# A change to a kernel

A Trainium2 kernel in raw Bass. Each change is traced through the code before it is run; then its result is given, and at the end why.

## The inputs

From the reference program:

~~~python
kernel_name = 'mk_conv_preact_d2_conv_nchw128_4916a9'
~~~

The reference program's inputs, by name, type and shape:

~~~text
x: float32 [8, 128, 256, 256]
L0_conv_w_c1: float32 [128, 512]
L0_conv_b_c1: float32 [128]
L0_conv_bn1_g: float32 [128]
L0_conv_bn1_b: float32 [128]
L0_conv_dw_w: float32 [128, 1, 3, 3]
L0_conv_dw_b: float32 [128]
L0_conv_gn_g: float32 [128]
L0_conv_gn_b: float32 [128]
L0_conv_pw1_w: float32 [128, 128]
L0_conv_pw1_b: float32 [128]
L0_conv_pw2_w: float32 [128, 128]
L0_conv_pw2_b: float32 [128]
L0_conv_w_c2: float32 [512, 128]
L0_conv_b_c2: float32 [512]
L0_conv_bn2_g: float32 [512]
L0_conv_bn2_b: float32 [512]
L1_conv_kernel: float32 [4, 4]
~~~

## The kernel

This version passes the check below. Parts that the changes do not touch are left out, as marked.

~~~python
import numpy as np
import concourse.bass as bass
from concourse import mybir
from contextlib import ExitStack
F32 = mybir.dt.float32
F32R = mybir.dt.float32r
BF16 = mybir.dt.bfloat16
ALU = mybir.AluOpType
ACT = mybir.ActivationFunctionType
AX = mybir.AxisListType
B, C, H, W = 8, 128, 256, 256
HW = H * W
H2, W2 = H // 2, W // 2
HW2 = H2 * W2
GRP = 4
NG = C // GRP
EPS = 1e-5
BANK = 512
TAPS = 9
BN_W = 6
V_BC1, V_BN1G, V_BN1B, V_DWB, V_GNG, V_GNB, V_PW1B, V_PW2B = range(8)
V_BC2, V_BN2G, V_BN2B, V_DWW = 8, 12, 16, 20
V_ALL = V_DWW + TAPS
K_ID = 0
# ... lines 25 to 30 left out
K_QM = K_M48 + 48
K_ALL = K_QM + C // 16
# ... lines 33 to 41 left out
    for kh in range(4):
# ... lines 43 to 45 left out
    for kh in range(4):
# ... lines 47 to 53 left out
    def __init__(self, engine, semaphore, base=0):
        self.engine, self.semaphore, self.base, self.n = engine, semaphore, base, 0
    def link(self, instruction):
        self.n += 1
        instruction.then_inc(self.semaphore, 1)
        self.engine.wait_ge(self.semaphore, self.base + self.n)
def build(nc, x, vec, wc1, pw1, pw2, wc2, kern, halo_k, const, out):
    z_d = nc.dram_tensor("z_scratch", (C, B, HW2), F32, kind="Internal").ap()
    u_d = nc.dram_tensor("u_scratch", (C, B, HW2), F32, kind="Internal").ap()
    y_d = nc.dram_tensor("y_scratch", (B, C, H, W), F32, kind="Internal").ap()
    with ExitStack() as keep:
        def sbk(name, shape, dt=F32):
            return keep.enter_context(nc.sbuf_tensor(name, shape, dt))
        V = sbk("vectors", [128, V_ALL])
        KR = sbk("blur_taps", [128, 16])
        neg_half = sbk("neg_half", [128, NG])
# ... lines 70 to 73 left out
        sem = lambda name: keep.enter_context(nc.semaphore(name))
# ... lines 75 to 77 left out
        K = sbk("constants", [128, K_ALL])
        n128 = sbk("mean_over_channels", [128, 128])
        quarter = sbk("quarter", [128, 128])
        gram = sbk("gram", [128, C + 1])
        keepers.update(K=K, n128=n128, quarter=quarter, gram=gram)
# ... lines 83 to 89 left out
        keepers.update(bn2_a=bn2_a, bn2_d=bn2_d, ll_sum=ll_sum, y_sq=y_sq, nm_b=nm_b, rs_b=rs_b)
# ... lines 91 to 94 left out
STR = 4
AGAIN = CH1 - RES
ZP = 6
# ... lines 98 to 114 left out
STREAM = [item for item in numbered(LOAD_ORDER) if item[0] != "a"]
# ... lines 116 to 118 left out
def phase_conv1(nc, kp, x, vec, wc1, kern, halo_k, const, z_d):
    V = kp["V"]
    CW = ROWS1 * W
    ZW = CW // 4
    with ExitStack() as ctx:
        sb = lambda name, shape, dt=F32: ctx.enter_context(nc.sbuf_tensor(name, shape, dt))
        ps = lambda name, shape: ctx.enter_context(nc.psum_tensor(name, shape, F32))
        sem = kp["sem"]
# ... lines 127 to 143 left out
        small = ps("small1", [128, 4])
# ... lines 145 to 155 left out
        s_rs = sem("rstd_ready")
# ... lines 157 to 163 left out
        zv = z_d.rearrange("c b n -> b c n")
        block = ctx.enter_context(nc.Block())
        def wait_loaded(engine, b, kind, i, last):
# ... lines 167 to 172 left out
            else:
                at = STREAM_AT[(kind, i)]
                batch = b if kind == "r" else b - 1
                engine.wait_ge(s_flow[at % STR], batch * (FILLS * 16) + (FILLS0 + at // STR + 1) * 16)
        @block.sync
        def _(sp):
            for dst, src in ((g4[:], const[:, K_G4:K_G4 + C]), (V[:], vec), (w_sub, wc1), (kp["KR"][:], kern)):
                sp.dma_start(dst, src).then_inc(s_const, 16)
            def fetch(b, kind, i, slot):
                dst, done = (home[:, i, :], s_home[i]) if kind == "a" else (flow[:, slot, :], s_flow[slot])
                c0 = chunk_of(kind, i) * CW
                sp.dma_start(dst, xv[bass.ds(b, 1), :, c0:c0 + CW].rearrange("b c n -> c (b n)")).then_inc(done, 16)
            def wait_taken(b, less, kind, i):
                if kind == "s":
                    sp.wait_ge(s_stat, b * CH1 - less * CH1 + COUNT_AT[(kind, i)] + 1)
                else:
                    sp.wait_ge(s_conv, b * CH1 - less * CH1 + CONV_AT[(kind, i)] + 1)
# ... lines 190 to 194 left out
            def body(b, first):
                nxt = b + 1
                now = nxt - 1
                for kind, i in numbered(LOAD_ORDER):
# ... lines 199 to 204 left out
                    if at >= STR:
                        before = STREAM[at - STR]
                        wait_taken(into, less - (before[0] == "s"), *before)
                    elif first:
                        wait_taken(into, less, *flowing[at - STR])
                    else:
                        before = STREAM[at - STR]
                        wait_taken(into, less + (before[0] != "s"), *before)
                    fetch(into, kind, i, at % STR)
            body(0, True)
            with sp.Fori(1, B - 1) as b:
                body(b, False)
            for i in range(AGAIN):
                if i >= STR:
                    wait_taken(B - 1, 0, "r", i - STR)
                else:
                    before = STREAM[i - STR]
                    wait_taken(B - 1, before[0] != "s", *before)
                fetch(B - 1, "r", i, i % STR)
        @block.gpsimd
        def _(pool):
            pool.memset(kp["neg_half"][:], -0.5).then_inc(s_set, 1)
            pool.wait_ge(s_set, 1)
            with pool.Fori(0, B) as b:
                pool.wait_ge(s_ve, b + 1)
                nc.gpsimd.tensor_tensor(rs[:], ve[:], kp["neg_half"][:, 0:1], ALU.pow).then_inc(s_rs, 1)
        @block.vector
        def _(dve):
            dve.wait_ge(s_const, 16 * 4)
            pair = w_sub.rearrange("p (a b) o -> p a b o", b=2)
            nc.vector.tensor_tensor(t_ab[:, 0:2, :], pair[:, :, 0, :], pair[:, :, 1, :], ALU.add).then_inc(s_prep, 1)
# ... lines 236 to 239 left out
            nc.vector.tensor_tensor(wp[:, :, 0, :], tp[:, :, 0, :], tp[:, :, 1, :], ALU.add).then_inc(s_prep, 1)
            nc.vector.tensor_tensor(wp[:, :, 1, :], tp[:, :, 0, :], tp[:, :, 1, :], ALU.subtract).then_inc(s_prep, 1)
            dve.wait_ge(s_prep, 4)
            nc.vector.tensor_scalar(w_ph[:], w_ph[:], 0.5, None, ALU.mult).then_inc(s_prep, 1)
            dve.wait_ge(s_prep, 5)
            def count(b, q, prologue):
# ... lines 246 to 252 left out
                for k in range(CW // BANK):
                    piece = (home if kind == "a" else flow)[:, at, k * BANK:(k + 1) * BANK]
                    ins = nc.vector.bn_stats(stats[:, q * (CW // BANK) + k, :], piece)
                ins.then_inc(s_stat, 1)
            def fold(b):
# ... lines 258 to 263 left out
                ch.link(nc.vector.tensor_copy(kp["x_gmean"][:, bass.ds(b, 1)], small[:, 0:1]))
                ch.link(nc.vector.tensor_copy(kp["x_cmean"][:, bass.ds(b, 1)], mv[:, 0:1]))
                ch.link(nc.vector.tensor_tensor(d[:], mv[:, 0:1], small[:, 0:1], ALU.subtract))
                ch.link(nc.vector.scalar_tensor_tensor(d[:], d[:], d[:], mv[:, 1:2], ALU.mult, ALU.add))
                ch.link(nc.vector.tensor_copy(negb[:], small[:, 0:1]))
                nc.vector.tensor_copy(mv[:, 1:2], d[:]).then_inc(s_mv, 1)
                dve.wait_ge(s_avg, b * 2 + 2)
                nc.vector.tensor_scalar(ve[:], small[:, 1:2], EPS, None, ALU.add).then_inc(s_ve, 1)
                dve.wait_ge(s_rs, b + 1)
                nc.vector.tensor_scalar(w_f[:], w_ph[:], rs[:], None, ALU.mult).then_inc(s_fold, 1)
                dve.wait_ge(s_bmm, b + 1)
                dve.wait_ge(s_sq, b * CH1 + ZP)
                nc.vector.tensor_scalar(bias[:], small[:, 2:3], -1.0, None, ALU.mult).then_inc(s_bias, 1)
                assert ch.n == LINKS1
            for q in range(CH1):
                count(0, q, True)
            with dve.Fori(0, B - 1) as b:
                fold(b)
                for q in range(CH1):
                    count(b + 1, q, False)
            fold(B - 1)
        @block.tensor
        def _(pe):
            pe.wait_ge(s_const, 16 * 4)
            def body(b, last):
                pe.wait_ge(s_mv, b * 2 + 1)
                nc.tensor.matmul(small[:, 0:1], g4[:], mv[:, 0:1], start=True, stop=True).then_inc(s_avg, 1)
                pe.wait_ge(s_mv, b * 2 + 2)
                nc.tensor.matmul(small[:, 1:2], g4[:], mv[:, 1:2], start=True, stop=True).then_inc(s_avg, 1)
                pe.wait_ge(s_fold, b + 1)
                for p in range(4):
                    ins = nc.tensor.matmul(small[:, 2:3], w_f[:, p, :], negb[:], start=(p == 0), stop=(p == 3))
                ins.then_inc(s_bmm, 1)
                for q, (kind, i) in enumerate(CONVS):
                    wait_loaded(pe, b, kind, i, last)
                    pe.wait_ge(s_sq, b * CH1 + max(q, ZP - 1) + 1)
                    at = i if kind == "a" else (i if last else STREAM_AT[(kind, i)]) % STR
                    chunk = (home if kind == "a" else flow)[:, at, :]
                    px = chunk.rearrange("c (i a j e) -> c a e i j", a=2, e=2, j=W2)
                    for half in range(ZW // BANK):
                        rows = slice(half * 4, half * 4 + 4)
                        for p in range(4):
                            ins = nc.tensor.matmul(zp[q % ZP][:, half * BANK:(half + 1) * BANK],
                                                   w_f[:, p, :], px[:, p // 2, p % 2, rows, :],
                                                   start=(p == 0), stop=(p == 3))
                    ins.then_inc(s_conv, 1)
# ... lines 310 to 313 left out
        def _(act):
            act.sem_inc(s_sq, ZP)
            for i in range(ZT):
                act.sem_inc(s_zst[i], 16)
            with act.Fori(0, B) as b:
                act.wait_ge(s_bias, b + 1)
                for q, (kind, i) in enumerate(CONVS):
                    act.wait_ge(s_conv, b * CH1 + q + 1)
                    act.wait_ge(s_zst[q % ZT], b * 16 * (CH1 // ZT) + 16 * (q // ZT + 1))
                    nc.scalar.activation(zt[:, q % ZT, :], zp[q % ZP][:], ACT.Identity, bias=bias[:],
                                         accum_out=kp["z_sum"][:, bass.ds(b * CH1 + q, 1)]).then_inc(s_evac, 1)
                    act.wait_ge(s_evac, b * CH1 + q + 1)
                    nc.scalar.activation(zp[q % ZP][:], zp[q % ZP][:], ACT.Square, bias=bias[:],
                                         accum_out=kp["z_sq"][:, bass.ds(b * CH1 + q, 1)]).then_inc(s_sq, 1)
                    chunk = chunk_of(kind, i)
                    act.dma_start(zv[bass.ds(b, 1), :, chunk * ZW:(chunk + 1) * ZW].rearrange("b c n -> c (b n)"),
# ... lines 330 to 354 stand in the diff
    with ExitStack() as ctx:
# ... lines 356 to 385 stand in the diff
        s_fill = sem("gap_rows_zeroed")
        s_lk = sem("vector_link2")
        s_lk_tap = sem("tap_link")
        s_lk_ln = sem("layer_norm_link")
# ... lines 390 to 397 stand in the diff
        s_oo = sem("depthwise_complete")
        s_o = sem("o_stats_done")
        s_lnm = sem("ln_columns_ready")
        s_lna = sem("ln_average_ready")
        s_ln = sem("pw1_folded_ready")
        s_lnb = sem("pw1_bias_product")
        s_b1 = sem("pw1_bias_ready")
        s_p1 = sem("pw1_ready")
        s_g1 = sem("gelu1_ready")
        s_p2 = sem("pw2_ready")
# ... lines 408 to 500 stand in the diff
            lk = Chain(dve, s_lk)
            lk.link(nc.vector.memset(gram[:], 0.0))
            lk.link(nc.vector.reduce_sum(t[:, 0:1], kp["z_sum"][:], AX.X))
            lk.link(nc.vector.reduce_sum(t[:, 1:2], kp["z_sq"][:], AX.X))
            lk.link(nc.vector.tensor_scalar(t[:, 0:2], t[:, 0:2], 1.0 / N, None, ALU.mult))
            lk.link(nc.vector.tensor_tensor(t[:, 4:5], t[:, 0:1], t[:, 0:1], ALU.mult))
            lk.link(nc.vector.tensor_tensor(t[:, 4:5], t[:, 1:2], t[:, 4:5], ALU.subtract))
            nc.vector.tensor_scalar(t[:, 2:3], t[:, 4:5], EPS, None, ALU.add).then_inc(s_pow, 1)
            lk.link(nc.vector.tensor_tensor(t[:, 5:6], t[:, 0:1], V[:, V_BC1:V_BC1 + 1], ALU.add))
            lk.link(nc.vector.tensor_tensor(t[:, 6:7], V[:, V_BC1:V_BC1 + 1], t[:, 5:6], ALU.subtract))
            dve.wait_ge(s_rs, 1)
            lk.link(nc.vector.tensor_tensor(bn1_a[:], t[:, 3:4], V[:, V_BN1G:V_BN1G + 1], ALU.mult))
# ... lines 513 to 548 stand in the diff
                nc.vector.scalar_tensor_tensor(t[:, 1:2], t[:, 0:1], t[:, 0:1], mv[:, 1:2],
# ... lines 550 to 561 stand in the diff
                nc.vector.scalar_tensor_tensor(t[:, 7:8], t[:, 8:9], t[:, 6:7], V[:, V_GNB:V_GNB + 1],
# ... lines 563 to 672 stand in the diff
                b = l // STEPS
                act.wait_ge(s_p1, l + 1)
                if l >= 2:
                    act.wait_ge(s_p2, l - 1)
# ... lines 677 to 706 stand in the diff
XW = ROWS3 * W
XS = 4
US = 4
YS = 8
KS = 4
AHEAD3 = 2
LAG_SPLIT = 3
LAG_BLUR = 4
LAG_LOAD = AHEAD3 + 1
LAG_STORE = AHEAD3 + LAG_BLUR + 1
LAG_SEAM = LAG_STORE + 2
PADW = W + 4
QUAD = 4
NQ = NG // QUAD
# ... lines 721 to 726 left out
def phase_tail(nc, kp, wc2, x, u_d, y_d, out):
    K, V, neg_half, gram, quarter = kp["K"], kp["V"], kp["neg_half"], kp["gram"], kp["quarter"]
# ... lines 729 to 731 left out
    with ExitStack() as ctx:
        sb = lambda name, shape, dt=F32: ctx.enter_context(nc.sbuf_tensor(name, shape, dt))
        ps = lambda name, shape: ctx.enter_context(nc.psum_tensor(name, shape, F32))
        sem = kp["sem"]
# ... lines 736 to 743 left out
        u_t = sb("u_in", [128, US, UW])
# ... lines 745 to 771 left out
        cv = [ps(f"conv2_psum{s}", [128, BANK]) for s in range(4)]
        bl = [ps(f"blur_psum{t}", [128, GRP, W]) for t in range(2)]
        small = cv[2]
        s_w = sem("conv2_weights_loaded")
# ... lines 776 to 779 left out
        s_rs = sem("rstd_ready3")
# ... lines 781 to 783 left out
        s_u = [sem(f"u_in_loaded{i}") for i in range(US)]
# ... lines 785 to 814 left out
        uv = u_d.rearrange("c b n -> b c n")
# ... lines 816 to 819 left out
        def phases(engine, body):
            body(0, FIRST)
            body(1, SECOND)
            with engine.Fori(2, B) as b:
# ... lines 824 to 827 left out
        def _(sp):
            sp.dma_start(w[:], wc2).then_inc(s_w, 16)
            def load_unit(b, k):
                sp.wait_ge(s_sq, b * UNITS + k + 1)
                sp.dma_start(u_t[:, k % US, :],
                             uv[bass.ds(b, 1), :, k * UW:(k + 1) * UW].rearrange("b c n -> c (b n)")
                             ).then_inc(s_u[k % US], 16)
                sp.wait_ge(s_yst[k % XS], b * (16 * UNITS // XS) + 16 * (k // XS) + 16)
                sp.dma_start(x_t[:, k % XS, :],
                             xv[bass.ds(b, 1), :, k * XW:(k + 1) * XW].rearrange("b c n -> c (b n)")
                             ).then_inc(s_x[k % XS], 16)
            def load_group(b, k):
                g = k - LAG_LOAD
                n = group_at(b, MIDDLE, k, LAG_LOAD)
                if g == 0:
                    for i in range(XS):
                        sp.wait_ge(s_yst[i], b * (16 * UNITS // XS) + 16)
                    sp.sem_inc(s_whole, 1)
                slot = g % YS
                sp.wait_ge(s_st[slot], b * (32 * NG // YS) - 32 * NG // YS + 32 * (g // YS) + 32)
                for t in range(2):
                    sp.dma_start(y_t[:, slot, t], yr[bass.ds(n * GRP, GRP), t * 128:(t + 1) * 128, :].rearrange(
                        "c p w -> p c w")).then_inc(s_in[slot], 16)
                if g % QUAD == 0:
                    q = g // QUAD
                    sp.wait_ge(s_sc, b * NQ - NQ + q + 1)
                    sp.dma_start(seam_t[:, q % 2, :], yr[bass.ds(n * GRP, 16), 125:131, :]).then_inc(s_sin[q % 2], 16)
                    sp.wait_ge(s_sst[q % KS], b * (16 * NQ // KS) - 16 * NQ // KS + 16 * (q // KS) + 16)
                    sp.dma_start(keep_t[:, q % KS, :], yr[bass.ds(n * GRP, 16), 127:130, :]).then_inc(s_sin[q % 2], 16)
# ... lines 857 to 887 left out
        def _(pool):
# ... lines 889 to 896 left out
            def rests(b, phase, k):
# ... lines 898 to 904 left out
                for t in range(2):
                    part = slice(t * GRP, (t + 1) * GRP)
# ... lines 907 to 922 left out
        def _(dve):
# ... lines 924 to 943 left out
            for kw in range(4):
                for kh in range(4):
                    for to, first, cols in ((band, K_TM, 128), (sband, K_SM, 48)):
                        rows = 96 if to is sband else 128
# ... lines 948 to 966 left out
            def pairs(b, k):
                for p in range(2):
                    dve.wait_ge(s_ge, b * (4 * UNITS) + 4 * k + 2 * p + 2 + 4)
                    for m, op in enumerate((ALU.add, ALU.subtract)):
                        ins = nc.vector.tensor_tensor(sums_t[:, 2 * m + p, :], g_t[:, k % 2, p, :], cv[2 * p + 1][:], op)
                    ins.then_inc(s_s1, 1)
            def quads(b, k):
# ... lines 974 to 976 left out
                for e, op in enumerate((ALU.add, ALU.subtract)):
                    ins = nc.vector.tensor_tensor(dv[:, :, e], sv[:, :, 0], sv[:, :, 1], op)
# ... lines 979 to 998 left out
            def body(b, phase):
# ... lines 1000 to 1002 left out
                for k in range(LAG_BLUR if phase == END else UNITS):
# ... lines 1004 to 1016 left out
                    if done and k == 2:
                        dve.wait_ge(s_grs, b)
                        dve.wait_ge(s_gl, b * LINKS_GN)
                        for j, col in enumerate((9, 8)):
                            nc.vector.tensor_scalar(spread[:, j, :], K[:, K_GM:K_GM + NG], st[:, col:col + 1],
                                                    None, ALU.mult)
                            ins = nc.vector.tensor_scalar(spread_s[:, j, :], K[:, K_QM:K_QM + NQ], st[:, col:col + 1],
# ... lines 1024 to 1241 left out
        taps = a(L1_conv_kernel)[::-1, ::-1]
        rows = np.zeros((128, 4), np.float32)
# ... lines 1244 to 1272 left out
~~~

## The check

Each version is built for the chip and then run in the instruction-level simulator with its race detector on. The run must end, and the outputs must be finite and agree with the reference within bounds. A version can fail by a data race, a semaphore race, a deadlock, NaN or inf, wrong values, a read of memory that it has not written, or a refusal by the build. The simulator fills memory that was never written with NaN and refuses most reads of bytes that still belong to an earlier tile. The race detector takes semaphore waits and drains, with what follows from them, as order. Queue order serves between TensorE's matmuls and transposes, except in the row-tile case below; on another engine it does not order a compute instruction's write after an earlier compute instruction's read, whatever the distance. It also counts as data races, when nothing orders them, two engines on one PSUM bank and 32-partition quadrant, reads included; two matmuls from different row tiles of one tiling mode into one bank and quadrant; and two Pool instructions in which different Q7 cores both read or both write the same 16 partitions, the cores being counted from each operand's start partition. A wait on an engine's compute instruction covers its earlier compute instructions. Most reads of SBUF or PSUM bytes last written under another tensor's name are refused, padding included.

## Change 1, to the kernel above

~~~diff
--- before.py
+++ after.py
@@ -330,25 +330,36 @@
                                   zt[:, q % ZT, :]).then_inc(s_zst[q % ZT], 16)
             for i in range(ZT):
                 act.wait_ge(s_zst[i], 16 + 16 * B * CH1 // ZT)
-R2 = BANK // W2
+R2 = 8
+UNIT2 = R2 * W2
+HALF = BANK
 STEPS = H2 // R2
 ALL2 = B * STEPS
-PE_TAPS = 2
-ACT_TAPS = 3
-DVE_TAPS = TAPS - PE_TAPS - ACT_TAPS
-BEHIND = 7
-LEAVE = STEPS + BEHIND
-BLOCKS = STEPS + 1 + BEHIND + 1
-O_SLOTS = STEPS + BEHIND - 3
-LAG_Z = 1
-LAG_TR = 1
-LAG_EVAC = 2
-LAG_GRAM = 3
-LAG_DW = 3
-LAG_TAPS = 4
-LAG_LAST = 3
-LAG_STATS = 5
-AHEAD = 2
+HALVES = 2 * STEPS
+RING = 6
+O_SLOTS = 19
+PR_SLOTS = 6
+LOADED = 3
+LEAVE = 21
+ALONE = LEAVE - 2
+LAG_TAPS = 2
+LAG_STATS = 3
+LAG_COLUMNS = LAG_STATS - 1
+LAG_NORM = LAG_COLUMNS + 1
+LAG_BIAS = LAG_NORM + 1
+FIRST_TAPS = (3, 3, 3)
+STEADY_TAPS = (1, 4, 4)
+PE_MOST = max(FIRST_TAPS[0], STEADY_TAPS[0])
+def split_of(e):
+    return FIRST_TAPS if e < ALONE else STEADY_TAPS
+DVE_BEFORE = [0]
+ACT_BEFORE = [0]
+ADD_BEFORE = [0]
+for unit in range(ALL2):
+    DVE_BEFORE.append(DVE_BEFORE[-1] + split_of(unit)[1])
+    ACT_BEFORE.append(ACT_BEFORE[-1] + split_of(unit)[2])
+    ADD_BEFORE.append(ADD_BEFORE[-1] + split_of(unit)[2] - 1)
+PRODUCTS = [(e, n) for e in range(ALL2) for n in range(split_of(e)[2])]
 def phase_mix(nc, kp, pw1, pw2, const, z_d, u_d):
     K, V, n128, neg_half = kp["K"], kp["V"], kp["n128"], kp["neg_half"]
     gram = kp["gram"]
@@ -356,30 +367,30 @@
         sb = lambda name, shape, dt=F32: ctx.enter_context(nc.sbuf_tensor(name, shape, dt))
         ps = lambda name, shape: ctx.enter_context(nc.psum_tensor(name, shape, F32))
         sem = kp["sem"]
-        plane = sb("h_ring", [128, 4 * BLOCKS + 2, W2 + 2])
-        o_buf = sb("depthwise_out", [128, O_SLOTS, BANK])
-        z_in = sb("z_in", [128, 4, BANK])
-        diag = sb("tap_diagonals", [128, PE_TAPS, C])
+        ring = sb("h_ring", [128, R2 * RING + 2, W2 + 2])
+        o_buf = sb("depthwise_out", [128, O_SLOTS, UNIT2])
+        z_in = sb("z_in", [128, LOADED, UNIT2])
+        h_in = sb("h_in", [128, LOADED, UNIT2])
+        diag = sb("tap_diagonals", [128, PE_MOST, C])
         w1 = sb("pw1_weights", [128, C])
         w1f = sb("pw1_folded", [128, 2, C])
         w2 = sb("pw2_weights", [128, C])
-        v_t = sb("gelu1_out", [128, 2, BANK])
-        products = sb("tap_products", [128, 2, ACT_TAPS, BANK])
-        u_t = sb("u_tile", [128, 4, BANK])
+        v_t = sb("gelu1_out", [128, 2, UNIT2])
+        products = sb("tap_products", [128, PR_SLOTS, UNIT2])
+        u_t = sb("u_tile", [128, LOADED, UNIT2])
         u_tr = sb("u_transposed", [128, 2, 4, C + 1])
-        bst = sb("o_stats", [128, STEPS, BN_W])
+        bst = sb("o_stats", [128, HALVES, BN_W])
         mv = sb("o_mean_var", [128, 2])
         waiter = sb("waiter2", [128, 1])
         t = sb("small_columns", [128, 10])
         bn1_a = sb("bn1_scale", [128, 1])
         bn1_d = sb("bn1_shift", [128, 1])
         b1 = sb("pw1_bias", [128, 2])
-        dw_p = [ps(f"dw_psum{i}", [128, BANK]) for i in range(2)]
-        p1_p = ps("pw1_psum", [128, BANK])
-        p2_p = ps("pw2_psum", [128, BANK])
-        tr_p = [ps(f"transpose_psum{i}", [128, BANK]) for i in range(2)]
+        dw_p = ps("dw_psum", [128, UNIT2])
+        p1_p = ps("pw1_psum", [128, UNIT2])
+        p2_p = ps("pw2_psum", [128, UNIT2])
+        tr_p = ps("transpose_psum", [128, BANK])
         g_p = ps("gram_psum", [128, BANK])
-        small = ps("small2", [128, 4])
         s_w = sem("pw_weights_loaded")
         s_id = sem("identity_loaded")
         s_zero = sem("ring_edges_zeroed")
@@ -390,8 +401,10 @@
         s_pow = sem("pow_wanted2")
         s_rs = sem("rstd_ready2")
         s_bn1 = sem("bn1_ready")
-        s_z = [sem(f"z_loaded{i}") for i in range(4)]
+        s_z = [sem(f"z_loaded{i}") for i in range(LOADED)]
         s_h = sem("h_rows_ready")
+        s_hst = [sem(f"h_stored{i}") for i in range(8)]
+        s_hin = [sem(f"h_loaded{i}") for i in range(LOADED)]
         s_dw = sem("dw_psum_ready")
         s_pr = sem("tap_products_ready")
         s_add = sem("tap_products_added")
@@ -408,93 +421,121 @@
         s_u = sem("u_ready")
         s_tr = sem("u_transposed_psum")
         s_ut = sem("u_transposed_sbuf")
-        s_gm = sem("gram_step_done")
+        s_gm = sem("gram_half_done")
         s_gacc = sem("gram_added")
-        s_ust = [sem(f"u_stored{i}") for i in range(4)]
+        s_ust = [sem(f"u_stored{i}") for i in range(LOADED)]
         zv = z_d.rearrange("c b n -> b c n")
         uv = u_d.rearrange("c b n -> b c n")
         block = ctx.enter_context(nc.Block())
-        def block_of(e):
+        def place_of(e):
             return e // STEPS * (STEPS + 1) + e % STEPS
-        def tap(k, e):
+        def last_reader(at):
+            b, j = divmod(at, STEPS + 1)
+            return b * STEPS + min(j + 1, STEPS - 1) if j < STEPS else min((b + 1) * STEPS, ALL2 - 1)
+        def wait_place(engine, at):
+            if at < RING:
+                return
+            engine.wait_ge(s_oo, last_reader(at - RING) + 1)
+            b, j = divmod(at - RING, STEPS + 1)
+            if j < STEPS:
+                e = b * STEPS + j
+                engine.wait_ge(s_hst[e % 8], 16 * (e // 8 + 1))
+        def tap(k, e, first=0, rows=R2):
             kh, kw = k // 3, k % 3
-            r = block_of(e) % BLOCKS * R2 + kh
-            return plane[:, r:r + R2, kw:kw + W2]
+            r = place_of(e) % RING * R2 + kh + first
+            return ring[:, r:r + rows, kw:kw + W2]
         def rows_of(e):
-            r = 1 + block_of(e) % BLOCKS * R2
-            return plane[:, r:r + R2, 1:1 + W2]
-        def freed_by(at):
-            if at < BLOCKS:
-                return None
-            b, j = divmod(at - BLOCKS, STEPS + 1)
-            return b * STEPS + min(j, STEPS - 1)
+            r = 1 + place_of(e) % RING * R2
+            return ring[:, r:r + R2, 1:1 + W2]
         def wait_rows(engine, e):
             if e % STEPS == STEPS - 1:
                 engine.wait_ge(s_h, e + 1)
                 engine.wait_ge(s_fill, e // STEPS + 1)
             else:
                 engine.wait_ge(s_h, e + 2)
+        def tap_psum(e):
+            return p2_p if e < ALONE and e % 2 == 1 else dw_p
+        def by_rows(flat):
+            return flat.rearrange("p (r c) -> p r c", c=W2)
         @block.sync
         def _(sp):
             sp.dma_start(K[:, 0:C], const[:, 0:C]).then_inc(s_id, 16)
-            def load(e):
-                if e >= 4:
-                    sp.wait_ge(s_h, e - 3)
+            def part(d, e):
                 b, j = divmod(e, STEPS)
-                sp.dma_start(z_in[:, e % 4, :], zv[b, :, j * BANK:(j + 1) * BANK]).then_inc(s_z[e % 4], 16)
-            def store(l):
+                return d[b, :, j * UNIT2:(j + 1) * UNIT2]
+            def load_z(e):
+                if e >= LOADED:
+                    sp.wait_ge(s_h, e - LOADED + 1)
+                sp.dma_start(z_in[:, e % LOADED, :], part(zv, e)).then_inc(s_z[e % LOADED], 16)
+            def store_h(e):
+                sp.wait_ge(s_h, e + 1)
+                sp.dma_start(by_rows(part(zv, e)), rows_of(e)).then_inc(s_hst[e % 8], 16)
+            def load_h(l):
+                if l >= LOADED:
+                    sp.wait_ge(s_u, l - LOADED + 1)
+                sp.wait_ge(s_hst[l % 8], 16 * (l // 8 + 1))
+                sp.dma_start(h_in[:, l % LOADED, :], part(zv, l)).then_inc(s_hin[l % LOADED], 16)
+            def store_u(l):
                 sp.wait_ge(s_u, l + 1)
-                b, j = divmod(l, STEPS)
-                sp.dma_start(uv[b, :, j * BANK:(j + 1) * BANK], u_t[:, l % 4, :]).then_inc(s_ust[l % 4], 16)
-            for p in range(-AHEAD, ALL2 + LEAVE):
-                if p + AHEAD < ALL2:
-                    load(p + AHEAD)
-                if p == 0:
-                    sp.dma_start(w1[:], pw1).then_inc(s_w, 16)
-                    sp.dma_start(w2[:], pw2).then_inc(s_w, 16)
-                    sp.dma_start(K[:, C:], const[:, C:]).then_inc(s_w, 16)
-                if p >= LEAVE:
-                    store(p - LEAVE)
+                sp.dma_start(part(uv, l), u_t[:, l % LOADED, :]).then_inc(s_ust[l % LOADED], 16)
+            load_z(0)
+            load_z(1)
+            sp.dma_start(w1[:], pw1).then_inc(s_w, 16)
+            sp.dma_start(w2[:], pw2).then_inc(s_w, 16)
+            sp.dma_start(K[:, C:], const[:, C:]).then_inc(s_w, 16)
+            for p in range(ALL2 + LEAVE + 1):
+                l = p - LEAVE
+                if p + 2 < ALL2:
+                    load_z(p + 2)
+                if 0 <= p - 1 < ALL2:
+                    store_h(p - 1)
+                if 0 <= l + 2 < ALL2:
+                    load_h(l + 2)
+                if 0 <= l - 1:
+                    store_u(l - 1)
             sp.wait_ge(s_w, 48)
-            for i in range(4):
-                sp.wait_ge(s_ust[i], 16 * ALL2 // 4)
+            for i in range(LOADED):
+                sp.wait_ge(s_ust[i], 16 * len(range(i, ALL2, LOADED)))
         @block.gpsimd
         def _(pool):
-            pool.memset(plane[:, 0:1, :], 0.0).then_inc(s_zero, 1)
-            pool.memset(plane[:, 1:4 * BLOCKS + 2, 0:W2 + 2:W2 + 1], 0.0).then_inc(s_zero, 1)
+            pool.memset(ring[:, 0:1, :], 0.0).then_inc(s_zero, 1)
+            pool.memset(ring[:, 1:R2 * RING + 2, 0:W2 + 2:W2 + 1], 0.0).then_inc(s_zero, 1)
             pool.memset(u_tr[:, :, :, C:C + 1], 1.0).then_inc(s_zero, 1)
             pool.memset(n128[:], 1.0 / C).then_inc(s_zero, 1)
             pool.memset(kp["quarter"][:], 1.0 / GRP).then_inc(s_zero, 1)
             def gap(b):
                 at = b * (STEPS + 1) + STEPS
-                last = freed_by(at)
-                if last is not None:
-                    pool.wait_ge(s_u, last + 1)
-                r = 1 + at % BLOCKS * R2
-                if at % BLOCKS == 0:
-                    pool.memset(plane[:, 4 * BLOCKS + 1, :], 0.0)
-                pool.memset(plane[:, r:r + R2, :], 0.0).then_inc(s_fill, 1)
-            pool.wait_ge(s_pow, 1)
-            nc.gpsimd.tensor_tensor(t[:, 3:4], t[:, 2:3], neg_half[:, 0:1], ALU.pow).then_inc(s_rs, 1)
-            for e in range(ALL2 + 1):
+                wait_place(pool, at)
+                r = 1 + at % RING * R2
+                if at % RING == 0:
+                    pool.memset(ring[:, R2 * RING + 1, :], 0.0)
+                if at % RING == RING - 1:
+                    pool.memset(ring[:, 0, :], 0.0)
+                pool.memset(ring[:, r:r + R2:R2 - 1, :], 0.0).then_inc(s_fill, 1)
+            def power(n):
+                pool.wait_ge(s_pow, n)
+                nc.gpsimd.tensor_tensor(t[:, 3:4], t[:, 2:3], neg_half[:, 0:1], ALU.pow).then_inc(s_rs, 1)
+            def sum_products(e, n):
+                first = products[:, ACT_BEFORE[e] % PR_SLOTS, :]
+                pool.wait_ge(s_pr, ACT_BEFORE[e] + n + 1)
+                if n > 1:
+                    pool.wait_ge(s_add, ADD_BEFORE[e] + n - 1)
+                nc.gpsimd.tensor_tensor(first, first, products[:, (ACT_BEFORE[e] + n) % PR_SLOTS, :],
+                                        ALU.add).then_inc(s_add, 1)
+            power(1)
+            for e in range(ALL2):
                 b, j = divmod(e, STEPS)
                 if j == STEPS - 4:
                     gap(b)
-                if j == 1 and b >= 1 or e == ALL2:
-                    pool.wait_ge(s_pow, b + 1)
-                    nc.gpsimd.tensor_tensor(t[:, 3:4], t[:, 2:3], neg_half[:, 0:1], ALU.pow).then_inc(s_rs, 1)
-                if e == ALL2:
-                    break
-                pr = products[:, e % 2]
-                for n in range(1, ACT_TAPS):
-                    pool.wait_ge(s_pr, e * ACT_TAPS + n + 1)
-                    if n > 1:
-                        pool.wait_ge(s_add, e * (ACT_TAPS - 1) + n - 1)
-                    nc.gpsimd.tensor_tensor(pr[:, 0, :], pr[:, 0, :], pr[:, n, :], ALU.add).then_inc(s_add, 1)
-                pool.wait_ge(s_add, (e + 1) * (ACT_TAPS - 1))
-                pool.wait_ge(s_lk_tap, (e + 1) * DVE_TAPS)
+                for n in range(1, split_of(e)[2]):
+                    sum_products(e, n)
+                    if n == 1 and j == 1 and b >= 1:
+                        power(b + 1)
+                pool.wait_ge(s_add, ADD_BEFORE[e + 1])
+                pool.wait_ge(s_lk_tap, DVE_BEFORE[e + 1])
                 o = o_buf[:, e % O_SLOTS, :]
-                nc.gpsimd.tensor_tensor(o, o, pr[:, 0, :], ALU.add).then_inc(s_oo, 1)
+                nc.gpsimd.tensor_tensor(o, o, products[:, ACT_BEFORE[e] % PR_SLOTS, :], ALU.add).then_inc(s_oo, 1)
+            power(B + 1)
         @block.vector
         def _(dve):
             N = float(B * HW2)
@@ -513,36 +554,38 @@
             nc.vector.scalar_tensor_tensor(bn1_d[:], t[:, 6:7], bn1_a[:], V[:, V_BN1B:V_BN1B + 1],
                                            ALU.mult, ALU.add).then_inc(s_bn1, 1)
             dve.wait_ge(s_id, 16)
-            for k in range(PE_TAPS):
+            for k in range(PE_MOST):
                 nc.vector.tensor_scalar(diag[:, k, :], K[:, K_ID:K_ID + C], V[:, V_DWW + k:V_DWW + k + 1],
                                         None, ALU.mult).then_inc(s_bn1, 1)
             taps = Chain(dve, s_lk_tap)
             def residual(l):
+                slot = l % LOADED
                 dve.wait_ge(s_p2, l + 1)
-                if l >= 4:
-                    dve.wait_ge(s_ust[l % 4], 16 * (l // 4))
-                    dve.wait_ge(s_tr, l - 3)
-                nc.vector.scalar_tensor_tensor(
-                    u_t[:, l % 4, :].rearrange("p (r c) -> p r c", c=W2),
-                    p2_p[:].rearrange("p (r c) -> p r c", c=W2), V[:, V_PW2B:V_PW2B + 1],
-                    rows_of(l), ALU.add, ALU.add).then_inc(s_u, 1)
-            def depthwise(e):
-                dve.wait_ge(s_dw, e + 1)
-                if e >= O_SLOTS:
+                dve.wait_ge(s_hin[slot], 16 * (l // LOADED + 1))
+                if l >= LOADED:
+                    dve.wait_ge(s_ust[slot], 16 * (l // LOADED))
+                    dve.wait_ge(s_tr, 2 * (l - LOADED) + 2)
+                nc.vector.scalar_tensor_tensor(u_t[:, slot, :], p2_p[:], V[:, V_PW2B:V_PW2B + 1],
+                                               h_in[:, slot, :], ALU.add, ALU.add).then_inc(s_u, 1)
+            def add_tap(e, n):
+                on_pe, on_dve, _ = split_of(e)
+                if n == 0:
+                    dve.wait_ge(s_dw, 2 * e + 2)
+                if n == on_dve - 1 and e >= O_SLOTS:
                     dve.wait_ge(s_p1, e - O_SLOTS + 1)
-                acc = dw_p[e % 2][:]
-                for n, k in enumerate(range(PE_TAPS, PE_TAPS + DVE_TAPS)):
-                    to = o_buf[:, e % O_SLOTS, :] if n == DVE_TAPS - 1 else acc
-                    taps.link(nc.vector.scalar_tensor_tensor(
-                        to.rearrange("p (r c) -> p r c", c=W2), tap(k, e),
-                        V[:, V_DWW + k:V_DWW + k + 1],
-                        acc.rearrange("p (r c) -> p r c", c=W2), ALU.mult, ALU.add))
+                acc = tap_psum(e)[:]
+                to = o_buf[:, e % O_SLOTS, :] if n == on_dve - 1 else acc
+                k = on_pe + n
+                taps.link(nc.vector.scalar_tensor_tensor(by_rows(to), tap(k, e), V[:, V_DWW + k:V_DWW + k + 1],
+                                                         by_rows(acc), ALU.mult, ALU.add))
             def statistics(e):
                 dve.wait_ge(s_oo, e + 1)
-                nc.vector.bn_stats(bst[:, e % STEPS, :], o_buf[:, e % O_SLOTS, :]).then_inc(s_o, 1)
+                for half in range(2):
+                    nc.vector.bn_stats(bst[:, 2 * e % HALVES + half, :],
+                                       o_buf[:, e % O_SLOTS, half * HALF:(half + 1) * HALF]).then_inc(s_o, 1)
             ln = Chain(dve, s_lk_ln)
             def norm_columns(b):
-                dve.wait_ge(s_o, (b + 1) * STEPS)
+                dve.wait_ge(s_o, (b + 1) * HALVES)
                 nc.vector.memset(waiter[:], 0.0)
                 ln.link(nc.vector.bn_aggr(mv[:], bst[:].rearrange("p a b -> p (a b)")))
                 ln.link(nc.vector.tensor_tensor(t[:, 0:1], mv[:, 0:1], V[:, V_DWB:V_DWB + 1], ALU.add))
@@ -550,12 +593,14 @@
                                                ALU.mult, ALU.add).then_inc(s_lnm, 1)
             def norm_variance(b):
                 dve.wait_ge(s_lna, b + 1)
-                ln.link(nc.vector.tensor_copy(t[:, 4:5], small[:, 0:1]))
-                ln.link(nc.vector.scalar_tensor_tensor(t[:, 5:6], t[:, 4:5], t[:, 4:5], small[:, 1:2],
+                ln.link(nc.vector.tensor_copy(t[:, 4:5], p1_p[:, 0:1]))
+                ln.link(nc.vector.scalar_tensor_tensor(t[:, 5:6], t[:, 4:5], t[:, 4:5], p1_p[:, 1:2],
                                                        ALU.mult, ALU.subtract))
                 nc.vector.tensor_scalar(t[:, 2:3], t[:, 5:6], -1.0, EPS, ALU.mult, ALU.add).then_inc(s_pow, 1)
                 ln.link(nc.vector.tensor_tensor(t[:, 8:9], V[:, V_DWB:V_DWB + 1], t[:, 4:5], ALU.subtract))
             def norm_fold(b):
+                if b == 0:
+                    dve.wait_ge(s_w, 48)
                 dve.wait_ge(s_rs, b + 2)
                 ln.link(nc.vector.tensor_tensor(t[:, 6:7], t[:, 3:4], V[:, V_GNG:V_GNG + 1], ALU.mult))
                 ln.link(nc.vector.tensor_scalar(w1f[:, b % 2, :], w1[:], t[:, 6:7], None, ALU.mult))
@@ -563,110 +608,135 @@
                                                ALU.mult, ALU.add).then_inc(s_ln, 1)
             def norm_bias(b):
                 dve.wait_ge(s_lnb, b + 1)
-                nc.vector.tensor_tensor(b1[:, b % 2:b % 2 + 1], small[:, 2:3], V[:, V_PW1B:V_PW1B + 1],
+                nc.vector.tensor_tensor(b1[:, b % 2:b % 2 + 1], tr_p[:, 0:1], V[:, V_PW1B:V_PW1B + 1],
                                         ALU.add).then_inc(s_b1, 1)
             def add_gram(b):
-                dve.wait_ge(s_gm, (b + 1) * STEPS)
+                dve.wait_ge(s_gm, (b + 1) * HALVES)
                 nc.vector.tensor_tensor(gram[:], gram[:], g_p[:, 0:C + 1], ALU.add).then_inc(s_gacc, 1)
                 dve.wait_ge(s_gacc, b + 1)
-            dve.wait_ge(s_w, 48)
-            for p in range(LAG_TAPS, ALL2 + LEAVE + LAG_GRAM + 1):
-                l = p - LEAVE
+            for p in range(LAG_TAPS, ALL2 + LEAVE + 2):
+                l, e = p - LEAVE, p - LAG_TAPS
                 b, j = divmod(p, STEPS)
-                if l >= STEPS and (l - LAG_GRAM - 1) % STEPS == STEPS - 1:
-                    add_gram((l - LAG_GRAM - 1) // STEPS)
+                tapping = e < ALL2
+                if j == LAG_BIAS and 1 <= b <= B:
+                    norm_bias(b - 1)
                 if 0 <= l < ALL2:
                     residual(l)
-                if j == LAG_STATS and 1 <= b <= B:
+                if l >= STEPS and (l - 1) % STEPS == 0:
+                    add_gram((l - 1) // STEPS - 1)
+                if j == LAG_NORM and 1 <= b <= B:
                     norm_variance(b - 1)
-                if j == LAG_STATS + 1 and 1 <= b <= B:
-                    norm_bias(b - 1)
-                if p - LAG_TAPS < ALL2:
-                    depthwise(p - LAG_TAPS)
-                if j == LAG_STATS and 1 <= b <= B:
-                    norm_fold(b - 1)
+                if tapping:
+                    add_tap(e, 0)
                 if 0 <= p - LAG_STATS < ALL2:
                     statistics(p - LAG_STATS)
-                if j == LAG_STATS - 1 and 1 <= b <= B:
+                if j == LAG_COLUMNS and 1 <= b <= B:
                     norm_columns(b - 1)
+                if j == LAG_NORM and 1 <= b <= B:
+                    norm_fold(b - 1)
+                if tapping:
+                    for n in range(1, split_of(e)[1]):
+                        add_tap(e, n)
         @block.tensor
         def _(pe):
-            pe.wait_ge(s_bn1, 1 + PE_TAPS)
+            pe.wait_ge(s_bn1, 1 + PE_MOST)
             pe.wait_ge(s_zero, 5)
             def taps_step(e):
                 wait_rows(pe, e)
-                if e >= 2:
-                    pe.wait_ge(s_lk_tap, (e - 1) * DVE_TAPS)
-                for k in range(PE_TAPS):
-                    ins = nc.tensor.matmul(dw_p[e % 2][:], diag[:, k, :], tap(k, e),
-                                           start=(k == 0), stop=(k == PE_TAPS - 1))
-                ins.then_inc(s_dw, 1)
+                before = e - 2 if e < ALONE else e - 1
+                if before >= 0:
+                    pe.wait_ge(s_lk_tap, DVE_BEFORE[before + 1])
+                count = split_of(e)[0]
+                for half in range(2):
+                    for k in range(count):
+                        ins = nc.tensor.matmul(tap_psum(e)[:, half * HALF:(half + 1) * HALF], diag[:, k, :],
+                                               tap(k, e, half * R2 // 2, R2 // 2),
+                                               start=(k == 0), stop=(k == count - 1))
+                    ins.then_inc(s_dw, 1)
             def pw2_step(l):
                 pe.wait_ge(s_g1, l + 1)
                 if l >= 1:
                     pe.wait_ge(s_u, l)
-                nc.tensor.matmul(p2_p[:], w2[:], v_t[:, l % 2, :], start=True, stop=True).then_inc(s_p2, 1)
+                else:
+                    pe.wait_ge(s_lk_tap, DVE_BEFORE[ALONE])
+                for half in range(2):
+                    at = slice(half * HALF, (half + 1) * HALF)
+                    ins = nc.tensor.matmul(p2_p[:, at], w2[:], v_t[:, l % 2, at], start=True, stop=True)
+                ins.then_inc(s_p2, 1)
             def pw1_step(l):
                 if l >= 1:
                     pe.wait_ge(s_g1, l)
                 if l % STEPS == 0:
                     pe.wait_ge(s_ln, l // STEPS + 1)
-                nc.tensor.matmul(p1_p[:], w1f[:, l // STEPS % 2, :], o_buf[:, l % O_SLOTS, :],
-                                 start=True, stop=True).then_inc(s_p1, 1)
-            def transpose_step(l):
+                for half in range(2):
+                    at = slice(half * HALF, (half + 1) * HALF)
+                    ins = nc.tensor.matmul(p1_p[:, at], w1f[:, l // STEPS % 2, :], o_buf[:, l % O_SLOTS, at],
+                                           start=True, stop=True)
+                ins.then_inc(s_p1, 1)
+            def transpose_half(l, half):
+                m = 2 * l + half
                 pe.wait_ge(s_u, l + 1)
-                if l >= 2:
-                    pe.wait_ge(s_ut, l - 1)
+                if m >= 1:
+                    pe.wait_ge(s_ut, m)
+                if half == 0 and (l + 1) % STEPS == 0 and l + 1 < ALL2:
+                    pe.wait_ge(s_b1, (l + 1) // STEPS + 1)
                 for q in range(4):
-                    ins = nc.tensor.transpose(tr_p[l % 2][:, q * C:(q + 1) * C],
-                                              u_t[:, l % 4, q * C:(q + 1) * C], K[:, K_ID:K_ID + C])
+                    at = half * HALF + q * C
+                    ins = nc.tensor.transpose(tr_p[:, q * C:(q + 1) * C], u_t[:, l % LOADED, at:at + C],
+                                              K[:, K_ID:K_ID + C])
                 ins.then_inc(s_tr, 1)
-            def gram_step(l):
-                j = l % STEPS
-                pe.wait_ge(s_ut, l + 1)
-                if j == 0 and l > 0:
-                    pe.wait_ge(s_gacc, l // STEPS)
+            def gram_half(l, half):
+                m = 2 * l + half
+                j = m % HALVES
+                pe.wait_ge(s_ut, m + 1)
+                if j == 0 and m > 0:
+                    pe.wait_ge(s_gacc, m // HALVES)
                 for q in range(4):
-                    ins = nc.tensor.matmul(g_p[:, 0:C + 1], u_tr[:, l % 2, q, 0:C], u_tr[:, l % 2, q, :],
-                                           start=(j == 0 and q == 0), stop=(j == STEPS - 1 and q == 3))
+                    ins = nc.tensor.matmul(g_p[:, 0:C + 1], u_tr[:, m % 2, q, 0:C], u_tr[:, m % 2, q, :],
+                                           start=(j == 0 and q == 0), stop=(j == HALVES - 1 and q == 3))
                 ins.then_inc(s_gm, 1)
-            for p in range(LAG_DW, ALL2 + LEAVE + LAG_GRAM):
+            for p in range(LAG_TAPS, ALL2 + LEAVE + 2):
                 l = p - LEAVE
                 b, j = divmod(p, STEPS)
-                if p == LAG_DW + 1:
-                    pe.wait_ge(s_w, 48)
                 if 0 <= l < ALL2:
                     pw2_step(l)
+                if j == LAG_BIAS and 1 <= b <= B:
+                    if b == 1:
+                        pe.wait_ge(s_w, 48)
+                    pe.wait_ge(s_ln, b)
+                    if l >= 1:
+                        pe.wait_ge(s_ut, 2 * l - 2)
+                    nc.tensor.matmul(tr_p[:, 0:1], w1[:], t[:, 7:8], start=True, stop=True).then_inc(s_lnb, 1)
                 if 0 <= l + 1 < ALL2:
                     pw1_step(l + 1)
-                if j == LAG_STATS and 1 <= b <= B:
+                if 0 <= l - 1 < ALL2:
+                    transpose_half(l - 1, 0)
+                if 0 <= l - 2:
+                    gram_half(l - 2, 1)
+                if j == LAG_NORM and 1 <= b <= B:
                     pe.wait_ge(s_lnm, b)
-                    nc.tensor.matmul(small[:, 0:2], n128[:], t[:, 0:2], start=True, stop=True).then_inc(s_lna, 1)
-                if j == LAG_STATS + 1 and 1 <= b <= B:
-                    pe.wait_ge(s_ln, b)
-                    nc.tensor.matmul(small[:, 2:3], w1[:], t[:, 7:8], start=True, stop=True).then_inc(s_lnb, 1)
-                if p - LAG_DW < ALL2:
-                    taps_step(p - LAG_DW)
-                if 0 <= l - LAG_TR < ALL2:
-                    transpose_step(l - LAG_TR)
-                if 0 <= l - LAG_GRAM:
-                    gram_step(l - LAG_GRAM)
+                    if l + 2 >= 1:
+                        pe.wait_ge(s_g1, l + 2)
+                    nc.tensor.matmul(p1_p[:, 0:2], n128[:], t[:, 0:2], start=True, stop=True).then_inc(s_lna, 1)
+                if p - LAG_TAPS < ALL2:
+                    taps_step(p - LAG_TAPS)
+                if 0 <= l - 1 < ALL2:
+                    transpose_half(l - 1, 1)
+                    gram_half(l - 1, 0)
         @block.scalar
         def _(act):
             act.wait_ge(s_bn1, 1)
             act.wait_ge(s_zero, 2)
             def gelu_first(e):
-                act.wait_ge(s_z[e % 4], 16 * (e // 4 + 1))
-                at = block_of(e)
-                last = freed_by(at)
-                if last is not None:
-                    act.wait_ge(s_u, last + 1)
-                rows = z_in[:, e % 4, :].rearrange("p (r c) -> p r c", c=W2)
-                if at % BLOCKS == BLOCKS - 1:
-                    nc.scalar.activation(plane[:, 0, 1:1 + W2], rows[:, R2 - 1, :], ACT.Gelu,
+                act.wait_ge(s_z[e % LOADED], 16 * (e // LOADED + 1))
+                at = place_of(e)
+                wait_place(act, at)
+                rows = by_rows(z_in[:, e % LOADED, :])
+                if at % RING == RING - 1:
+                    nc.scalar.activation(ring[:, 0, 1:1 + W2], rows[:, R2 - 1, :], ACT.Gelu,
                                          scale=bn1_a[:], bias=bn1_d[:])
-                if at % BLOCKS == 0 and at > 0:
-                    nc.scalar.activation(plane[:, 4 * BLOCKS + 1, 1:1 + W2], rows[:, 0, :], ACT.Gelu,
+                if at % RING == 0 and at > 0:
+                    nc.scalar.activation(ring[:, R2 * RING + 1, 1:1 + W2], rows[:, 0, :], ACT.Gelu,
                                          scale=bn1_a[:], bias=bn1_d[:])
                 nc.scalar.activation(rows_of(e), rows, ACT.Gelu, scale=bn1_a[:], bias=bn1_d[:]).then_inc(s_h, 1)
             def gelu_second(l):
@@ -677,30 +747,43 @@
                 if l % STEPS == 0:
                     act.wait_ge(s_b1, b + 1)
                 nc.scalar.activation(v_t[:, l % 2, :], p1_p[:], ACT.Gelu, bias=b1[:, b % 2:b % 2 + 1]).then_inc(s_g1, 1)
-            def evacuate(l):
-                act.wait_ge(s_tr, l + 1)
-                if l >= 2:
-                    act.wait_ge(s_gm, l - 1)
-                nc.scalar.activation(u_tr[:, l % 2, :, 0:C], tr_p[l % 2][:].rearrange("p (q c) -> p q c", c=C),
+            def evacuate(l, half):
+                m = 2 * l + half
+                act.wait_ge(s_tr, m + 1)
+                if m >= 2:
+                    act.wait_ge(s_gm, m - 1)
+                nc.scalar.activation(u_tr[:, m % 2, :, 0:C], tr_p[:].rearrange("p (q c) -> p q c", c=C),
                                      ACT.Copy).then_inc(s_ut, 1)
-            def tap_products(e):
-                wait_rows(act, e)
-                if e >= 2:
-                    act.wait_ge(s_oo, e - 1)
-                for n in range(ACT_TAPS):
-                    k = TAPS - ACT_TAPS + n
-                    nc.scalar.activation(products[:, e % 2, n, :].rearrange("p (r c) -> p r c", c=W2), tap(k, e),
-                                         ACT.Copy, scale=V[:, V_DWW + k:V_DWW + k + 1]).then_inc(s_pr, 1)
-            for p in range(LAG_Z, ALL2 + LEAVE + LAG_EVAC):
-                l = p - LEAVE
-                if 0 <= l < ALL2:
-                    gelu_second(l)
-                if p - LAG_Z < ALL2:
-                    gelu_first(p - LAG_Z)
-                if 0 <= l - LAG_EVAC:
-                    evacuate(l - LAG_EVAC)
-                if 0 <= p - LAG_LAST < ALL2:
-                    tap_products(p - LAG_LAST)
+            def tap_product(e, n):
+                if n == 0:
+                    wait_rows(act, e)
+                i = ACT_BEFORE[e] + n
+                if i >= PR_SLOTS:
+                    e0, n0 = PRODUCTS[i - PR_SLOTS]
+                    if n0 == 0:
+                        act.wait_ge(s_oo, e0 + 1)
+                    else:
+                        act.wait_ge(s_add, ADD_BEFORE[e0] + n0)
+                k = TAPS - split_of(e)[2] + n
+                nc.scalar.activation(by_rows(products[:, i % PR_SLOTS, :]), tap(k, e), ACT.Copy,
+                                     scale=V[:, V_DWW + k:V_DWW + k + 1]).then_inc(s_pr, 1)
+            for p in range(ALL2 + LEAVE + 2):
+                l, e = p - LEAVE, p - LAG_TAPS
+                tapping = 0 <= e < ALL2
+                if p < ALL2:
+                    gelu_first(p)
+                if tapping:
+                    for n in range(2):
+                        tap_product(e, n)
+                if 0 <= l + 1 < ALL2:
+                    gelu_second(l + 1)
+                if 0 <= l - 1 < ALL2:
+                    evacuate(l - 1, 0)
+                if tapping:
+                    for n in range(2, split_of(e)[2]):
+                        tap_product(e, n)
+                if 0 <= l - 1 < ALL2:
+                    evacuate(l - 1, 1)
 ROWS3 = 8
 UNITS = H // ROWS3
 UW = ROWS3 * W // 4
~~~

### Trace

1. The diff, in order.
 - Constants: R2=8, UNIT2=1024, STEPS=16, ALL2=128, HALVES=32, RING=6, O_SLOTS=19, PR_SLOTS=6, LOADED=3, LEAVE=21, ALONE=19, LAG_COLUMNS=2, LAG_NORM=3, LAG_BIAS=4, and prefix sums of taps.
 - Buffers: `ring` has 50 rows; `h_in` is new; `dw_p`, `p1_p`, `p2_p` take two banks each, `tr_p` and `g_p` one each; `small` is gone.
 - Semaphores: `s_hst` (8) and `s_hin` (3) are new; `s_z` and `s_ust` become 3 each.
 - SP: `store_h` writes h over z in DRAM and `load_h` brings it back.
 - Pool: gap rows, `power`, `sum_products`.
 - DVE: `residual` from `h_in`, `add_tap`, statistics by halves; norm columns are read from `p1_p` and the bias product from `tr_p`.
 - PE: all steps by halves; the norm matmul writes `p1_p`, the bias matmul writes `tr_p[:, 0:1]`.
 - ACT: `tap_product`, `evacuate` by halves, new order.

2. Space. PSUM is 3·2+1+1 = 8 banks, which fits exactly. Each matmul half is 512 fp32, one bank. In SBUF the large tensors are 26000 (ring) + 77824 (o_buf) + 24576 (z_in, h_in) + 24576 (products) + 12288 (u_t) + 8192 (v_t) + about 8500 bytes, roughly 178 KiB. The kept constants are partly in left-out lines, so the total cannot be formed.

3. Ring reuse: can a place be overwritten while it is still read? For e=16, place 17, `wait_place` looks at place 11, `last_reader` is 12, and `s_oo >= 13` follows. `o` of 12 waits on all its products and `DVE_BEFORE[13]`, and DVE waited on `s_dw`, so the three reading engines are covered; `s_hst` covers the store. Gap place 16 is read by e=15 (first row) and e=16 (last row). The gap writes `r:r+R2:R2-1`, rows r and r+7, and `last_reader(16)` gives 16. The copies in rows 0 and 49 are written at places 5 and 0 mod 6, and past the first round their old readers are no later than the awaited one; at place 5 itself `wait_place` awaits nothing, and row 0's old reader, e=0, is covered by the `s_oo >= 1` that ACT awaits in `tap_product(2, 0)`. This closes.

4. DRAM and the small slots. `store_h(e)` waits `s_h >= e+1`, so z has been loaded and used. `load_h(l)` waits for `s_hst[l % 8]`. Reuse of `h_in` waits `s_u`; reuse of `u_t` waits `s_ust` and `s_tr >= 2(l-3)+2`. Two stores eight apart cannot mix on one semaphore, since the store six places back is awaited by `gelu_first` or, where the place is a gap, by Pool's `gap`, which ACT follows through `s_fill` in `wait_rows`. This closes.

5. Products: at e=20, n=2, the slot last held e=19, n=0, so `s_oo >= 20` is awaited. `o` of 19 needs DVE iteration 21, and ACT is in iteration 22, so no cycle arises. Where the slot last held a product with n of 1 or more, the wait is on `s_add`. The `power(2)` call sits after e=17, n=1 on Pool, while DVE `norm_fold(0)` at p=19 needs it; both products of e=17 come before `gelu_second` on ACT. It closes for later batches, and `power(9)` stands after the loop for the last.

6. `p2_p` is shared by taps of odd e < 19 and by pw2. `pw2_step(0)` waits `DVE_BEFORE[19]`, all taps through e=18. `taps_step(19)` uses `before = 18`. Ordered.

7. `p1_p` as the home of the norm averages. At p=35 (b=2) l=14, and the norm matmul waits `s_g1 >= 16`, so `gelu_second(15)` has finished reading. The next writer is `pw1_step(16)` at p=36, preceded by `pe.wait_ge(s_ln, b)` with b=2. `s_ln` comes from `norm_fold(1)`, after `norm_variance(1)` read both columns. Closed.

8. `tr_p` as the home of the bias product. Two orders are needed: the bias matmul after the previous evacuation, and the next transpose after DVE reads the product.
 First order, p=36, l=15: `pe.wait_ge(s_ut, 2 * l - 2)` is 28, covering m=0..27. Transposes issued so far end at (13,1), m=27. Closed.
 Second order: the reader is `norm_bias(1)`, `nc.vector.tensor_tensor(b1[...], tr_p[:, 0:1], ...)`, first in DVE iteration 36, signalled by `s_b1`. Which PE line waits on it?

9. PE iteration 36 continues with `pw1_step(16)`, waiting `s_g1 >= 16` and `s_ln >= 2`, then `transpose_half(l - 1, 0)` = `transpose_half(14, 0)`. Its waits are `s_u >= 15`, `s_ut >= 28`, and the conditional `if half == 0 and (l + 1) % STEPS == 0`. With l=14, (14+1) % 16 = 15, so the `s_b1` wait is skipped. The condition first holds at l=15, called in iteration 37, one iteration late.

10. Could another wait imply the read? `s_u >= 15` is `residual(14)`, in DVE iteration 35, before `norm_bias(1)`. `s_ln >= 2` is also iteration 35. `s_g1 >= 16` is `gelu_second(15)`, while the ACT wait on `s_b1 >= 2` belongs to `gelu_second(16)`. `s_ut >= 28` is an evacuation from ACT iteration 35. None follows `norm_bias(1)`. The transpose at q=0 writes `tr_p[:, 0:128]`, the very column DVE reads, in the same bank and all four quadrants. The Trainium skill's PSUM page says two engines on one bank and quadrant are not arbitrated and raise a collision, so order must come from a semaphore.

11. Is it met on every batch? For b=1, p=20 gives l=-1, so no transpose follows and pw1 waits `s_ln`. For b=2..8, p=16b+4 and the transpose index is 16b-18, so the residue of l+1 is always 15. Seven batches carry the unordered pair. Two pw1 matmuls lie between, so DVE probably reads first and values may survive, but nothing orders the pair.

12. Remaining places. A `bst` slot is rewritten after the linked `bn_aggr`. Rewriting `o_buf` at e=19 follows `s_p1 >= 1` and the `s_o >= 32` wait at p=18. `add_gram` is matched by `s_gacc` before the next j=0 gram. No deadlock was found: the PE, ACT and DVE waits all point to the same or earlier iterations.

13. Weighing: the single fault found is the missing order between `norm_bias` on DVE and `transpose_half(16b-18, 0)` on PE, present on every schedule from the second batch's statistics on. Nothing met earlier stops the run. The forecast is a data race on the `tr_p` bank.

Verdict before the run: it fails with a data race (chance of passing: 6 in 100).

### Result

The version failed with a data race.

~~~text
PsumBankConflict: PSUM bank conflict (core 0): DVE READ(transpose_psum) and the earlier PE WRITE(transpose_psum) both use PSUM bank 6, partitions 0-31, and nothing orders them: the earlier instruction is PE instruction #1510 and engine DVE is only synchronized with PE instructions through #1504.
Prior Instruction I-7845 :  PE Matmult out=[dt.float32@transpose_psum_set+384:[[512, 128], [1, 128]]] in=[dt.float32@constants_set:[[1144, 128], [1, 128]], dt.float32@u_tile_set+2432:[[3072, 128], [1, 128]]] start_tensor_calc=True stop_tensor_calc=True is_transpose=True tile_size=(128, 128) tile_position=(0, 0)  update:S[u_transposed_psum]++1
Current Instruction I-5242 : DVE TensorTensor wait:S[pw1_bias_product]>=2 out=[dt.float32@pw1_bias_set+1:[[2, 128], [1, 1]]] in=[dt.float32@transpose_psum_set:[[512, 128], [1, 1]], dt.float32@vectors_set+6:[[29, 128], [1, 1]]] op=AluOpType.add  update:S[pw1_bias_ready]++1
~~~

## Trying a fix

Step 9 found this. I-5242, waiting `pw1_bias_product` >= 2, is `norm_bias(1)`; #1510, from `u_tile` + 2432 (slot 2, column 384), is q=3 of `transpose_half(14, 0)`. The order ends at #1504, the bias matmul. The wait must fall at l=14, for `s_b1` >= 2, and likewise in later batches.

~~~diff
--- before.py
+++ after.py
@@ -679,6 +679,6 @@
                 if m >= 1:
                     pe.wait_ge(s_ut, m)
-                if half == 0 and (l + 1) % STEPS == 0 and l + 1 < ALL2:
-                    pe.wait_ge(s_b1, (l + 1) // STEPS + 1)
+                if half == 0 and (l + 2) % STEPS == 0 and l + 2 < ALL2:
+                    pe.wait_ge(s_b1, (l + 2) // STEPS + 1)
                 for q in range(4):
                     at = half * HALF + q * C
~~~

At transpose index 16b-18 the new condition holds and awaits `s_b1` >= b for b=2..8, exactly the read by `norm_bias(b-1)`. That read needs only the bias matmul, which PE issued earlier in the same iteration, so no cycle arises. Index 126 is excluded, so no ninth count is awaited. Later transposes inherit the order in the PE queue. What remains is a second fault hidden behind this one. Chance of passing: 86 in 100.

The patched version passed the check.

The pass confirms that the moved guard orders the seven reads against the transposes and that, on the paths this run executed, no later fault or deadlock was hidden behind it; the patched version was not run on a chip. The patch cures the fault with one semaphore wait. It gives up the freedom of `transpose_half(16b-18, 0)`, and of the PE work queued behind it, to overlap `norm_bias(b-1)`. The words "needs only the bias matmul" above are too narrow: the read also stands behind the earlier DVE work, which waits on nothing from this PE iteration, so there is still no cycle. No other printed place needs the same mending.

## Why change 1 failed

The rule is in the message and on the Trainium skill's PSUM page: two engines on one bank and quadrant must be ordered. Before the change the bias product lay in `small[:, 2:3]`, a PSUM tensor that no transpose wrote, so the transposes needed no such wait. A chip could be harmed too: an overlap raises a collision, and a late read takes transposed u in place of the bias product (not run).

The trace in hindsight. Steps 8 to 10 decided it: they asked which PE line waits for `norm_bias(1)` and found the guard one iteration late. The message confirms l=14, half 0.

Step 11 is false in "DVE probably reads first". The message has the PE write as the earlier instruction. In the code, DVE after `norm_fold(1)` still has three `add_tap` calls (n=1 to 3) before `norm_bias(1)`, while PE has only the bias matmul and two pw1 matmuls before the transposes.

Step 11's count of seven batches, b=2 to 8, holds. The SBUF total in step 2 was left open, resting on left-out lines; the pass shows that it fits. The patched version changes only the guard, which supports steps 3 to 7 and 12.

To carry over. When a small result moves into a PSUM bank that a pipelined loop also writes, number the first later write in that loop and check that a wait which covers the reader, directly or through what it implies, stands before that write, on the same trip or an earlier one.
